# A change to a kernel

A Trainium2 kernel in raw Bass. Each change is traced through the code before it is run; then its result is given, and at the end why.

## The inputs

The reference program's inputs, by name, type and shape:

~~~text
L0_attn_x: float32 [2, 2048, 256]
L0_attn_W_q: float32 [256, 256]
L0_attn_W_k: float32 [256, 256]
L0_attn_W_v: float32 [256, 256]
L0_attn_W_o: float32 [256, 256]
L0_ffn_w_router: float32 [256, 16]
L0_ffn_w_fc: float32 [16, 256, 128]
L0_ffn_w_gate: float32 [16, 256, 128]
L0_ffn_w_proj: float32 [16, 128, 256]
L0_c: float32 [2, 256]
L0_wmod: float32 [256, 1536]
L1_attn_Wq: float32 [256, 256]
L1_attn_Wk: float32 [256, 256]
L1_attn_Wv: float32 [256, 256]
L1_attn_Wo: float32 [256, 256]
L1_ffn_W_qkv: float32 [256, 768]
L1_ffn_b_qkv: float32 [768]
L1_ffn_W_gate: float32 [256, 8]
L1_ffn_b_gate: float32 [8]
L1_ffn_W_experts: float32 [8, 256, 256]
L1_ffn_b_experts: float32 [8, 256]
L1_c: float32 [2, 256]
L1_wmod: float32 [256, 1536]
~~~

## The kernel

This version passes the check below. Parts that the changes do not touch are left out, as marked.

~~~python
from collections import namedtuple
from contextlib import ExitStack
import numpy as np
import concourse.bass as bass
from concourse import mybir
ALU = mybir.AluOpType
ACT = mybir.ActivationFunctionType
AX = mybir.AxisListType
F32 = mybir.dt.float32
BF16 = mybir.dt.bfloat16
F32R = mybir.dt.float32r
I32 = mybir.dt.int32
U32 = mybir.dt.uint32
ds = bass.ds
P = 128
B, T, D = 2, 2048, 256
NH, HD = 16, 16
NT = B * T // P
TPB = T // P
G = 512
TPG = G // P
GPB = T // G
KH = D // P
HG = 4
NHG = NH // HG
AUG = HD + 1
# ... lines 27 to 31 left out
XROWS = SHIFT0 + LOROWS
HROWS = 64
PAIRS = 2
# ... lines 35 to 38 left out
EPS_LN, EPS_LIN = 1e-5, 1e-6
HALF = D // 2
NHH = NH // KH
# ... lines 42 to 63 left out
def load_and_modulate(nc, m, io):
    with ExitStack() as ctx:
        sb, pb, sem = allocators(ctx, nc, "mod")
# ... lines 67 to 74 left out
        rows = pb("mod_rows", [P, 2 * B, 512])
# ... lines 76 to 160 left out
    sb, pb, sem = allocators(ctx, nc, tag)
# ... lines 162 to 189 left out
        for half in range(KH):
# ... lines 191 to 195 left out
def ln_shift(nc, act, m, ln, n, b, layer, which, h_free=lambda: None, slot=0):
    act.wait_ge(ln.zT_ready, n + 1)
    h_free()
    for half in range(KH):
        shift = m.modv[:, layer, 2 * which, half, ds(b, 1)]
        scale = m.modv[:, layer, 2 * which + 1, half, ds(b, 1)]
# ... lines 202 to 204 left out
    sb, pb, sem = allocators(ctx, nc, tag)
# ... lines 206 to 216 left out
def split_store(sync, io, sp, n, b, q, paired):
    for a in range(4):
        sync.wait_ge(sp.lo_ready, n * 4 + a + 1)
        r = a % 2
        for part, (dram, row0) in enumerate((((io.q_hi, 0), (io.q_lo, NSHIFT)), ((io.k_hi, 0), (io.k_lo, 0)))[a // 2]):
            rows = dram[ds(b, 1)].rearrange("a h c t -> (a h) c t")[:, row0:row0 + HD, ds(q * G, G)]
# ... lines 223 to 226 left out
            sync.dma_start(dst, sp.parts[:, a, part].bitcast(F32)).then_inc(sp.stored, 16)
def store_values(sync, io, va, v_copied, v_stored, n, b, q):
    sync.wait_ge(v_copied, n * 2 + 2)
    for g in range(NHG):
        dst = io.v_rows[ds(b, 1), g].rearrange("a p t n -> (a p) t n")[:, ds(q * TPG, TPG)]
        sync.dma_start(dst, va[:, :, g * VROW:(g + 1) * VROW]).then_inc(v_stored, 16)
def project_layer0(nc, m, io):
    with ExitStack() as ctx:
        sb, pb, sem = allocators(ctx, nc, "qkv0")
        ln, sp = ln_buffers(ctx, nc, "qkv0", ring=2), split_buffers(ctx, nc, "qkv0")
        w_qk = sb("w_qk", [P, KH, 4 * P])
        w_v = sb("w_v", [P, KH, D])
        cos, sin = sb("cos", [P, T]), sb("sin", [P, T])
        prod = sb("prod", [P, 4, G])
        va = sb("va", [P, TPG, NH * AUG])
        qk_ps = pb("qk_ps", [P, 4, G])
        v_ps = pb("v_ps", [P, TPG, D])
        loaded, ones_set = sem("loaded"), sem("ones_set")
        qk_ready, v_ready, v_copied, v_stored = sem("qk_ready"), sem("v_ready"), sem("v_copied"), sem("v_stored")
# ... lines 246 to 248 left out
        def _(sync):
            sync.dma_start(w_qk[:], io.l0_wqk).then_inc(loaded, 16)
            sync.dma_start(w_v[:], io.l0_wv).then_inc(loaded, 16)
            sync.dma_start(cos[:], io.cos).then_inc(loaded, 16)
            sync.dma_start(sin[:], io.sin).then_inc(loaded, 16)
# ... lines 254 to 258 left out
            sync.wait_ge(v_stored, B * GPB * 16 * NHG)
            sync.wait_ge(sp.stored, B * GPB * 16 * 4 * NPART)
        @block.gpsimd
        def _(pool):
            nc.gpsimd.memset(va[:].rearrange("p t (h c) -> p (t h) c", c=AUG)[:, :, HD:AUG], 1.0).then_inc(ones_set, 1)
        @block.vector
        def _(dve):
# ... lines 266 to 268 left out
            dve.wait_ge(loaded, 64)
            dve.wait_ge(m.x_loaded[1], 16)
            with dve.Fori(0, B) as b:
                with dve.Fori(0, GPB) as q:
# ... lines 273 to 277 left out
                    for a in range(2):
                        dve.wait_ge(qk_ready, n * 4 + 2 * a + 2)
                        dve.wait_ge(sp.whole_ready, n * 4 + 2 * a)
                        for r, (src, by) in enumerate(((0, c), (1, s), (0, s), (1, c))):
                            nc.vector.tensor_tensor(prod[:, r], qk_ps[:, 2 * a + src], by, ALU.mult).then_inc(prod_ready, 1)
# ... lines 283 to 285 left out
                        nc.vector.tensor_tensor(sp.whole[:, 2 * a + 1], prod[:, 2], prod[:, 3], ALU.add).then_inc(sp.whole_ready, 1)
# ... lines 287 to 289 left out
        def _(act):
# ... lines 291 to 293 left out
            with act.Fori(0, B) as b:
                with act.Fori(0, GPB) as q:
# ... lines 296 to 301 left out
                    act.wait_ge(v_stored, n * (16 * NHG))
                    for pair in range(2):
# ... lines 304 to 306 left out
                        nc.scalar.activation(dst, src, ACT.Copy).then_inc(v_copied, 1)
# ... lines 308 to 310 left out
        def _(pe):
            ln_tensor(nc, pe, m, ln, 0)
            pe.wait_ge(loaded, 64)
            with pe.Fori(0, B * GPB // 2) as i:
                for slot in range(2):
# ... lines 316 to 325 left out
                    pe.wait_ge(v_copied, n * 2)
# ... lines 327 to 341 left out
def softmax_attention(nc, m, io, tag, zero_slots=False):
    with ExitStack() as ctx:
        sb, pb, sem = allocators(ctx, nc, tag)
# ... lines 345 to 358 left out
        o_ps = pb("o_ps", [P, G])
# ... lines 360 to 363 left out
        s_ready, exp_done, pv_done = sem("s_ready"), sem("exp_done"), sem("pv_done")
# ... lines 365 to 367 left out
        o_copied, inv_ready = sem("o_copied"), sem("inv_ready")
# ... lines 369 to 385 left out
        def load_q(eng, it, j):
            for half in range(2):
                row = half * HROWS
                for row0, rows, dram in ((0, HD, q_hi), (HD, HD, q_hi), (SHIFT0, LOROWS, q_lo)):
                    src = dram[ds(it, 1), j // GPB, half].rearrange("a c p t -> (a c) p t")
                    eng.dma_start(q_raw[row + row0:row + row0 + rows, j % QR],
                                  src[:, :, (j % GPB) * G:(j % GPB + 1) * G]).then_inc(q_loaded[j % QR], 16)
        def load_k(eng, it, g):
            for half in range(2):
                row = half * HROWS
                for row0, dram in ((0, k_hi), (HD, k_lo), (SHIFT0 + NSHIFT, k_hi)):
                    src = dram[ds(it, 1), g, half].rearrange("a c p t -> (a c) p t")
                    eng.dma_start(k_raw[row + row0:row + row0 + HD, g % 2], src).then_inc(k_loaded[g % 2], 16)
        def load_v(eng, it, g):
            eng.dma_start(v_sb[:, g % 2], vd[ds(it, 1), g].rearrange("a p t n -> (a p) t n")).then_inc(v_loaded[g % 2], 16)
        def store_shift(eng, n, j):
# ... lines 402 to 404 left out
            for part in range(NSHIFT):
                for half in range(2):
# ... lines 407 to 409 left out
                    eng.dma_start(dst, src[part:part + 1, half]).then_inc(shift_stored, 16)
        @block.sync
        def _(sync):
# ... lines 413 to 430 left out
            for r in range(QR):
                sync.wait_ge(q_loaded[r], NQ * (B * NHG * GPB // QR + (r < 3)))
# ... lines 433 to 437 left out
        def _(pool):
# ... lines 439 to 441 left out
            if zero_slots:
# ... lines 443 to 445 left out
                pool.wait_ge(exp_done, KT * HG)
# ... lines 447 to 451 left out
        def _(pe):
            def maxima(used, r, j, k, it2):
# ... lines 454 to 460 left out
                pair, tile, part = k // (TPG * GPB), k // GPB % TPG, k % GPB
                for half in range(2):
                    rows = slice(half * HROWS, half * HROWS + XROWS)
# ... lines 464 to 469 left out
            def scores(n, j, u, h, first=False):
                c = n * EXPS + u * HG + h
                if u == 0 and h == 0:
                    pe.wait_ge(shift_stored, NSH * (n + 1))
                if j == 0 and u == 0 and h < SB:
                    if not first:
                        pe.wait_ge(exp_done, n * EXPS)
                else:
                    pe.wait_ge(exp_done, c - SB + 1)
                pair, rows = h // 2, slice(h % 2 * HROWS, h % 2 * HROWS + XROWS)
                nc.tensor.matmul(s_ps[:, (j * EXPS + u * HG + h) % SB], k_sb[rows, j // GPB % 2, pair, u * P:(u + 1) * P],
                                 q_sb[rows, j % QR, pair], start=True, stop=True).then_inc(s_ready, 1)
            def values(n, j, u, it):
                pe.wait_ge(exp_done, n * EXPS + (u + 1) * HG)
                if u == 0:
                    pe.wait_ge(o_copied, n)
                    if j % GPB == 0:
                        g = j // GPB
                        pe.wait_ge(v_loaded[g % 2], 16 * (it * (NG // 2) + g // 2 + 1))
                for h in range(HG):
                    last = nc.tensor.matmul(o_ps[32 * h:32 * h + AUG], v_sb[:, j // GPB % 2, u, h * AUG:(h + 1) * AUG],
                                            probs[:, u % 2, h], start=(u == 0), stop=(u == KT - 1))
                last.then_inc(pv_done, 1)
            def turn_result(n, used, r):
                pe.wait_ge(o_copied, n + 1)
# ... lines 495 to 533 left out
        def _(act):
            def exps(n, j, u, h):
                c = n * EXPS + u * HG + h
                act.wait_ge(s_ready, c + 1)
                nc.scalar.activation(probs[:, u % 2, h], s_ps[:, (j * EXPS + u * HG + h) % SB], ACT.Exp,
                                     scale=float(HD) ** -0.5).then_inc(exp_done, 1)
            def copy_result(n, it, j):
                act.wait_ge(pv_done, (n + 1) * KT)
                act.wait_ge(slot_ready, result_ready(it, j))
                nc.scalar.activation(o_sb[:], o_ps[:], ACT.Copy).then_inc(o_copied, 1)
# ... lines 544 to 557 left out
            act.wait_ge(s_ready, NIT * NB * EXPS + SB)
        @block.vector
        def _(dve):
# ... lines 561 to 563 left out
            def row_maxima(n, j, s, taken):
                if s == 0:
                    dve.wait_ge(slot_taken, taken)
                    for half in range(2):
                        parts = part_max[:, j % 2, :, half].rearrange("p (a c) -> p a c", c=GPB)
                        ins = nc.vector.reduce_max(row_max[:, half * PAIRS * TPG:(half + 1) * PAIRS * TPG], parts, AX.X)
                    ins.then_inc(rowmax_step, 1)
# ... lines 571 to 582 left out
            def divide(n, it, j, used, r):
                heads = max_ps[:, r, 0].rearrange("p (t h c) -> p t h c", t=TPG, h=HG)
                dve.wait_ge(slot_ready, used + 1)
                nc.vector.reciprocal(inv[:], heads[:, :, :, HD]).then_inc(inv_ready, 1)
                dve.wait_ge(inv_ready, n + 1)
                dst = att[:, ds(it, 1), j // GPB, (j % GPB) * TPG:(j % GPB + 1) * TPG].rearrange("p a t (h c) -> p (a t) h c", h=HG)
                nc.vector.tensor_tensor(dst, heads[:, :, :, 0:HD], inv[:].unsqueeze(3).broadcast_to([P, TPG, HG, HD]),
                                        ALU.mult).then_inc(slot_taken, 1)
            nc.vector.memset(o_ps[:], 0.0).then_inc(o_zeroed, 1)
# ... lines 592 to 610 left out
    sb, pb, sem = allocators(ctx, nc, tag)
# ... lines 612 to 621 left out
        for half in range(KH):
# ... lines 623 to 628 left out
        for kh in range(KH):
# ... lines 630 to 633 left out
def wo_scalar(nc, act, wo, n):
    act.wait_ge(wo.a_turned, n + 1)
    act.wait_ge(wo.y_ready, n * 2)
    for half in range(KH):
        nc.scalar.activation(wo.aT[:, half], wo.aT_ps[:, half], ACT.Copy).then_inc(wo.aT_copied, 1)
def wo_vector(nc, dve, m, wo, n, b, layer):
    for pair in range(2):
        dve.wait_ge(wo.y_ready, n * 2 + pair + 1)
        gate = m.gates[:, layer, 0, ds(b, 1)].broadcast_to([P, 2, D])
        nc.vector.tensor_tensor(wo.y[:, 2 * pair:2 * pair + 2], wo.y_ps[:, 2 * pair:2 * pair + 2], gate, ALU.mult).then_inc(wo.y_scaled, 1)
    for pair in range(2):
        dve.wait_ge(wo.y_scaled, n * 2 + pair + 1)
        xs = m.x[:, ds(n * TPG + 2 * pair, 2)]
        nc.vector.tensor_tensor(xs, xs, wo.y[:, 2 * pair:2 * pair + 2], ALU.add).then_inc(wo.x_added, 1)
# ... lines 648 to 650 left out
    sb, pb, sem = allocators(ctx, nc, tag)
# ... lines 652 to 659 left out
def route_vector(nc, dve, m, rt, n, logits_ps, bias=None):
    E = rt.E
    done = [0]
    def step(ins):
        ins.then_inc(rt.step, 1)
# ... lines 665 to 699 left out
def finish_attention0_and_route(nc, m, io):
    with ExitStack() as ctx:
        sb, pb, sem = allocators(ctx, nc, "post0")
        ln, wo, rt = ln_buffers(ctx, nc, "post0"), wo_buffers(ctx, nc, "post0"), route_buffers(ctx, nc, "post0", E0)
        w_router = sb("w_router", [P, KH, E0])
        logits_ps = pb("logits_ps", [P, TPG, E0])
        loaded, z_kept, routed = sem("loaded"), sem("z_kept"), sem("routed")
# ... lines 707 to 709 left out
        def _(sync):
            sync.dma_start(wo.w[:], io.l0_wo).then_inc(wo.w_loaded, 16)
            sync.dma_start(w_router[:], io.w_router).then_inc(loaded, 16)
        LAST = B * GPB - 1
        @block.tensor
        def _(pe):
# ... lines 716 to 728 left out
            pe.wait_ge(loaded, 16)
# ... lines 730 to 738 left out
        def _(act):
            def copy_attention(n):
# ... lines 741 to 743 left out
                nc.scalar.activation(wo.a[:].rearrange("p t (g c) -> p g t c", g=NHG), src, ACT.Copy).then_inc(wo.a_ready, 1)
            def shift_and_keep(n):
                ln_shift(nc, act, m, ln, n, n // GPB, 0, 1, lambda: act.wait_ge(rt.logits_ready, n))
                act.wait_ge(ln.z_ready, n * TPG + TPG)
                nc.scalar.activation(m.z_all[:, ds(n * TPG, TPG)], ln.z[:], ACT.Copy).then_inc(z_kept, 1)
# ... lines 749 to 783 left out
def dispatch(nc, m, io):
    with ExitStack() as ctx:
        sb, pb, sem = allocators(ctx, nc, "disp")
        S = 2 * TPB
# ... lines 788 to 790 left out
        before = [sb(f"before{i}", [P, B, S, E0]) for i in range(2)]
# ... lines 792 to 808 left out
        def _(dve):
            n = [0]
            def step_done(*instructions):
                for ins in instructions:
                    ins.then_inc(step, 1)
# ... lines 814 to 841 left out
        def _(pool):
# ... lines 843 to 850 left out
            pool.wait_ge(rows_put, 16 * B * 2 * TPB)
def run_experts(nc, m, io):
    with ExitStack() as ctx:
        sb, pb, sem = allocators(ctx, nc, "moe")
        ET = B * CAP // P
        NSL = B * CAP
        rows = sb("rows", [P, 2, ET, D])
        w_gf = sb("w_gf", [P, 2, KH, 2 * HID])
        w_pr = sb("w_pr", [P, 2, D])
        hT = sb("hT", [P, KH, NSL])
# ... lines 861 to 864 left out
        loaded = [sem(f"loaded{r}") for r in range(2)]
# ... lines 866 to 871 left out
        def _(sync):
            def load(e, r):
                sync.dma_start(rows[:, r], tiles(io.slot_rows)[ds(e, 1)].rearrange("a p t d -> (a p) t d")).then_inc(loaded[r], 16)
                sync.dma_start(w_gf[:, r], io.w_gate_fc[ds(e, 1)].rearrange("a p k n -> (a p) k n")).then_inc(loaded[r], 16)
                sync.dma_start(w_pr[:, r], io.w_proj[ds(e, 1)].rearrange("a p n -> (a p) n")).then_inc(loaded[r], 16)
# ... lines 877 to 892 left out
        def _(pe):
            def turn(e, i, r):
                pe.wait_ge(loaded[r], 48 * (i + 1))
# ... lines 896 to 900 left out
            def expert(i, r, last_one=False):
# ... lines 902 to 904 left out
                for v in range(2):
                    for kh in range(KH):
                        last = nc.tensor.matmul(gf_ps[:, v], w_gf[:, r, kh, v * HID:(v + 1) * HID], hT[:, kh],
# ... lines 908 to 924 left out
        def _(act):
            def shift(e):
                act.wait_ge(turned, e + 1)
                act.wait_ge(gf_ready, e * 2)
                for half in range(KH):
                    for b in range(B):
                        cols = slice(b * CAP, (b + 1) * CAP)
                        nc.scalar.activation(hT[:, half, cols], rT_ps[:, half, cols], ACT.Identity,
                                             bias=m.modv[:, 0, 2, half, b:b + 1],
                                             scale=m.modv[:, 0, 3, half, b:b + 1]).then_inc(h_ready, 1)
# ... lines 935 to 944 left out
        def _(dve):
            with dve.Fori(0, E0 // 2) as i:
                for r in range(2):
# ... lines 948 to 951 left out
                    nc.vector.tensor_tensor(hid[:], act_gate[:], gf_ps[:, 1], ALU.mult).then_inc(hid_ready, 1)
                    dve.wait_ge(stored[r], i * 16)
                    for b in range(B):
                        dve.wait_ge(y_ready, e * 2 + b + 1)
                        gate = m.gates[:, 0, 1, b].unsqueeze(1).broadcast_to([P, 2, D])
                        nc.vector.tensor_tensor(y[:, r, 2 * b:2 * b + 2], y_ps[:, 2 * b:2 * b + 2], gate, ALU.mult).then_inc(y_scaled, 1)
def linear_attention(nc, m, io):
    with ExitStack() as ctx:
        sb, pb, sem = allocators(ctx, nc, "lin")
        ln = ln_buffers(ctx, nc, "lin")
        HV = NHH * AUG
        HW = P // HG
        qk_ps = pb("qk_ps", [P, 4, G])
        kv_ps = pb("kv_ps", [P, 2 * D])
        o_ps = pb("o_ps", [P, NHG, P])
# ... lines 967 to 977 stand in the diff
        kv_state = sb("kv_state", [P, 2, NHH, HW])
        o_sb = sb("o_sb", [P, NHG, P])
        den = sb("den", [P, NH])
        got = sb("got", [P, TPG, 2, D])
        rows_in = [sem(f"rows_in{t}") for t in range(TPG)]
# ... lines 983 to 989 stand in the diff
        st_ready, st_masked, st_added, den_step = sem("st_ready"), sem("st_masked"), sem("st_added"), sem("den_step")
        block = ctx.enter_context(nc.Block())
        TB1 = TPB + 1
# ... lines 993 to 1000 stand in the diff
            nc.gpsimd.memset(va[:].rearrange("p r (h c) -> p (r h) c", c=AUG)[:, :, HD:AUG], 1.0).then_inc(ones_set, 1)
            for tile in range(NT):
                t = tile % TPG
                if t == 0 and tile > 0:
                    pool.wait_ge(row_added, 2 * tile)
                for k in range(2):
                    nc.gpsimd.indirect_dma_start(
                        out=got[:, t, k], out_offset=None, in_=io.slot_out,
                        in_offset=bass.IndirectOffsetOnAxis(ap=m.get_at[:, tile // TPB, k, tile % TPB:tile % TPB + 1], axis=0),
                        bounds_check=SLOTS - 1, oob_is_err=False).then_inc(rows_in[t], 16)
        Q_HALVES, K_HALVES = (0, 1), (2, 3)
        @block.tensor
# ... lines 1013 to 1024 stand in the diff
                for g in range(NHG):
                    last = nc.tensor.transpose(turn_ps[:, g], o_sb[:, g], m.ident[:])
                last.then_inc(o_turned, 1)
            def project(halves):
                for a in halves:
                    for kh in range(KH):
                        last = nc.tensor.matmul(qk_ps[:, a], w_qk[:, kh, a * P:(a + 1) * P], ln.hT[:, kh],
# ... lines 1032 to 1038 stand in the diff
            with pe.Fori(0, B) as b:
                with pe.Fori(0, GPB) as q:
                    n = group_of(b, q)
# ... lines 1042 to 1084 stand in the diff
                        if half == 0:
                            pe.wait_ge(st_added, b * TB1 + q * TPG + TPG + 1)
                        else:
                            pe.wait_ge(wo.a_ready, (n + 1) * TPG)
                        for t in range(TPG):
                            last = nc.tensor.transpose(ln.zT[:, half, t * P:(t + 1) * P], ln.z[:, t, half * P:(half + 1) * P], m.ident[:])
                    last.then_inc(ln.zT_ready, 1)
                    wo_turn(nc, pe, m, wo, n, n * TPG + TPG)
                    pe.wait_ge(ln.h_ready, (n + 2) * KH)
                    project(K_HALVES)
# ... lines 1095 to 1140 stand in the diff
                        dve.wait_ge(rows_in[t], 32 * (n + 1))
                    else:
                        dve.wait_ge(row_added, n * 2 * TPG + t + 1)
                    x = m.x[:, ds(tile + t, 1)].rearrange("p a d -> p (a d)")
                    p = m.top_p[:, ds(b, 1), k, ds(tile % TPB + t, 1)].rearrange("p a t -> p (a t)")
                    nc.vector.scalar_tensor_tensor(x, got[:, t, k], p, x, ALU.mult, ALU.add).then_inc(row_added, 1)
            def relu(halves, n, first):
                for i, a in enumerate(halves):
                    dve.wait_ge(qk_ready, n * 4 + first + i + 1)
                    nc.vector.tensor_scalar(qkT[:, a], qk_ps[:, a], 0.0, EPS_LIN, ALU.max, ALU.add).then_inc(qk_copied, 1)
            def divide(n, t):
                c = n * TPG + t
                heads = turn_ps.rearrange("p g (h c) -> p (g h) c", c=HW)
                dve.wait_ge(o_turned, c + 1)
                nc.vector.tensor_scalar(den[:], heads[:, :, HD], EPS_LIN, None, ALU.add).then_inc(den_step, 1)
                dve.wait_ge(den_step, c * 2 + 1)
                nc.vector.reciprocal(den[:], den[:]).then_inc(den_step, 1)
                dve.wait_ge(den_step, c * 2 + 2)
                if t == 0:
                    dve.wait_ge(wo.a_turned, n)
                nc.vector.tensor_tensor(wo.a[:, t].rearrange("p (h c) -> p h c", c=HD), heads[:, :, 0:HD],
                                        den[:].unsqueeze(2).broadcast_to([P, NH, HD]), ALU.mult).then_inc(wo.a_ready, 1)
            def group(b, q, last_one=False):
                n = group_of(b, q)
# ... lines 1165 to 1183 stand in the diff
                    nc.vector.tensor_tensor(kv_new[:].rearrange("p a (h c) -> p a h c", c=AUG),
                                            st_ps.rearrange("p (a h c) -> p a h c", a=2, c=AUG),
# ... lines 1186 to 1192 stand in the diff
                        divide(n, t - 1)
                    if t < 2 and not last_one:
                        add_rows(n + 1, b_next, tile, t)
                    if t == 2:
                        if not last_one:
                            dve.wait_ge(row_added, (n + 2) * 2 * TPG)
                        ln_stats(nc, dve, m, ln, n + 1, tile)
                divide(n, TPG - 1)
                relu(K_HALVES, n + 1, 0)
                wo_vector(nc, dve, m, wo, n, b, 1)
            for k in range(2):
                add_rows(0, 0, 0, k)
# ... lines 1205 to 1211 stand in the diff
                    dve.wait_ge(o_ready, b * TPB)
                nc.vector.memset(kv_state[:], 0.0).then_inc(st_added, 1)
                with dve.Fori(0, GPB - (b == B - 1)) as q:
                    group(b, q)
            group(B - 1, GPB - 1, last_one=True)
def project_layer1_ffn(nc, m, io):
    with ExitStack() as ctx:
        sb, pb, sem = allocators(ctx, nc, "ffn1")
        ln, sp, rt = ln_buffers(ctx, nc, "ffn1", ring=2), split_buffers(ctx, nc, "ffn1"), route_buffers(ctx, nc, "ffn1", E1)
# ... lines 1221 to 1223 left out
        va = sb("va", [P, TPG, NH * AUG])
# ... lines 1225 to 1229 left out
        qk_ps = pb("qk_ps", [P, 4, G])
# ... lines 1231 to 1233 left out
        loaded, ones_set = sem("loaded"), sem("ones_set")
        qk_ready, v_ready, v_copied, v_stored = sem("qk_ready"), sem("v_ready"), sem("v_copied"), sem("v_stored")
# ... lines 1236 to 1240 left out
        def _(sync):
            for dst, src in ((w_qkv, io.w_qkv), (b_qk, io.b_qk), (b_v, io.b_v), (w_gate, io.w_gate1), (b_gate, io.b_gate1),
                             (w_exp, io.w_exp), (b_exp, io.b_exp)):
                sync.dma_start(dst[:], src).then_inc(loaded, 16)
            with sync.Fori(0, B) as b:
                with sync.Fori(0, GPB) as q:
                    n = group_of(b, q)
                    store_values(sync, io, va, v_copied, v_stored, n, b, q)
                    split_store(sync, io, sp, n, b, q, paired=False)
            sync.wait_ge(v_stored, B * GPB * 16 * NHG)
            sync.wait_ge(sp.stored, B * GPB * 16 * 4 * NPART)
        @block.gpsimd
        def _(pool):
            nc.gpsimd.memset(va[:].rearrange("p t (h c) -> p (t h) c", c=AUG)[:, :, HD:AUG], 1.0).then_inc(ones_set, 1)
        @block.tensor
        def _(pe):
            ln_tensor(nc, pe, m, ln, 0)
            pe.wait_ge(loaded, 7 * 16)
            with pe.Fori(0, B * GPB // 2) as i:
                for slot in range(2):
                    n = 2 * i + slot
                    hT = ln.hT[:, slot * KH:(slot + 1) * KH]
                    pe.wait_ge(ln.h_ready, n * KH + KH)
                    for t in range(TPG):
                        for kh in range(KH):
                            last = nc.tensor.matmul(logits_ps[:, t], hT[:, kh, t * P:(t + 1) * P], w_gate[:, kh],
# ... lines 1267 to 1285 left out
                    pe.wait_ge(v_copied, n * 2 + 2)
# ... lines 1287 to 1303 left out
        def _(act):
            act.wait_ge(loaded, 7 * 16)
# ... lines 1306 to 1308 left out
            with act.Fori(0, B) as b:
                with act.Fori(0, GPB) as q:
# ... lines 1311 to 1314 left out
                    for a in range(4):
                        act.wait_ge(qk_ready, n * 4 + a + 1)
                        nc.scalar.activation(sp.whole[:, a], qk_ps[:, a], ACT.Identity, bias=b_qk[:, a:a + 1]).then_inc(sp.whole_ready, 1)
# ... lines 1318 to 1321 left out
                    nc.scalar.activation(combT[:], combT_ps, ACT.Copy).then_inc(combT_copied, 1)
# ... lines 1323 to 1325 left out
        def _(dve):
            ln_stats(nc, dve, m, ln, 0, 0)
            ln_normalize(nc, dve, m, ln, 0, 0, lambda: None)
            dve.wait_ge(loaded, 7 * 16)
            dve.wait_ge(ones_set, 1)
            with dve.Fori(0, B) as b:
                with dve.Fori(0, GPB) as q:
# ... lines 1333 to 1335 left out
                    for k in range(2):
                        nc.vector.tensor_tensor(shares[:, k], rt.hot[:, k],
                                                rt.top[:, :, k:k + 1].broadcast_to([P, TPG, E1]), ALU.mult).then_inc(share_ready, 1)
                    dve.wait_ge(share_ready, n * 2 + 2)
                    nc.vector.tensor_tensor(comb[:], shares[:, 0], shares[:, 1], ALU.add).then_inc(comb_ready, 1)
                    dve.wait_ge(v_stored, n * (16 * NHG))
                    for pair in range(2):
                        dve.wait_ge(v_ready, n * 2 + pair + 1)
                        for t in (2 * pair, 2 * pair + 1):
                            ins = nc.vector.tensor_tensor(va[:, t].rearrange("p (h c) -> p h c", c=AUG)[:, :, 0:HD],
                                                          v_ps[:, t].rearrange("p (h c) -> p h c", c=HD),
                                                          b_v[:].rearrange("p (h c) -> p h c", c=HD), ALU.add)
                        ins.then_inc(v_copied, 1)
# ... lines 1349 to 1352 left out
                    for t in range(TPG):
# ... lines 1354 to 1359 left out
                        for e in range(E1):
# ... lines 1361 to 1363 left out
                            nc.vector.scalar_tensor_tensor(acc[:, t], qk_ps[:, e // 2, (e % 2) * D:(e % 2 + 1) * D], comb[:, t, e:e + 1],
                                                           acc[:, t], ALU.mult, ALU.add).then_inc(acc_step, 1)
                    dve.wait_ge(acc_step, (n + 1) * TPG * NACC)
                    gate = m.gates[:, 1, 1, ds(b, 1)].broadcast_to([P, TPG, D])
                    nc.vector.tensor_tensor(acc_g[:], acc[:], gate, ALU.mult).then_inc(gated, 1)
                    dve.wait_ge(gated, n + 1)
                    xs = m.x[:, ds(n * TPG, TPG)]
                    nc.vector.tensor_tensor(xs, xs, acc_g[:], ALU.add).then_inc(x_added, 1)
                    dve.wait_ge(x_added, n + 1)
def add_attention_and_store(nc, m, io):
    with ExitStack() as ctx:
        sb, pb, sem = allocators(ctx, nc, "end")
# ... lines 1376 to 1380 left out
        def _(dve):
            for n in range(B * GPB):
# ... lines 1383 to 1386 left out
                for t in range(TPG):
                    ins = nc.vector.tensor_tensor(scaled[:, n % 2, t].rearrange("p (g c) -> p g c", g=NHG), src[:, t],
                                                  m.gates[:, 1, 1, b].rearrange("p (g c) -> p g c", g=NHG), ALU.mult)
                ins.then_inc(y_scaled, 1)
                dve.wait_ge(y_scaled, n + 1)
                xs = m.x[:, n * TPG:(n + 1) * TPG]
                nc.vector.tensor_tensor(xs, xs, scaled[:, n % 2], ALU.add).then_inc(y_added, 1)
# ... lines 1394 to 1401 left out
def declare_state(nc, ctx):
    sb, _, sem = allocators(ctx, nc, "all")
# ... lines 1404 to 1407 left out
    m.ident, m.ident_b = sb("ident", [P, P]), sb("ident_b", [P, P], BF16)
    m.triu, m.triu_b = sb("triu", [P, P]), sb("triu_b", [P, P], BF16)
# ... lines 1410 to 1412 left out
    m.top_p, m.top_e = sb("top_p", [P, B, 2, TPB]), sb("top_e", [P, B, 2, TPB])
    m.get_at = sb("get_at", [P, B, 2, TPB], I32)
    m.chosen = sb("chosen", [P, B, 2, TPB, E0], BF16)
    return m
def build_program(nc, tensors, out):
    dram = lambda name, shape, dt=F32: nc.dram_tensor(name, shape, dt).ap()
    io = named(out=out, **tensors,
               q_hi=dram("q_hi", [B, NH, HD, T]), q_lo=dram("q_lo", [B, NH, LOROWS, T]),
               k_hi=dram("k_hi", [B, NH, HD, T]), k_lo=dram("k_lo", [B, NH, HD, T]),
               shift=dram("shift", [P, CUTS]),
               v_rows=dram("v_rows", [B, NHG, P, TPB, VROW]),
               slot_rows=dram("slot_rows", [SLOTS, D]), slot_out=dram("slot_out", [SLOTS, D]))
    with ExitStack() as ctx:
# ... lines 1426 to 1428 left out
        with nc.sbuf_tensor("z_all", [P, NT, D], F32) as z_all:
            m.z_all = z_all
            with nc.sbuf_tensor("att0", [P, B, NHG, TPB, HG * HD], F32) as att:
# ... lines 1432 to 1437 left out
        with nc.sbuf_tensor("att1", [P, B, NHG, TPB, HG * HD], F32) as att:
# ... lines 1439 to 1441 left out
def host_layout(inputs):
    f = lambda name: np.ascontiguousarray(inputs[name])
    halves = lambda w: np.ascontiguousarray(w.reshape(KH, P, -1).transpose(1, 0, 2))
    pairs = lambda w: w.reshape(NH, HD // 2, 2, D).transpose(2, 0, 1, 3).reshape(D, D)
    pos = np.arange(T, dtype=np.float32)[None, :]
    freq = np.exp(np.float32(-np.log(10000.0)) * np.arange(0, HD, 2, dtype=np.float32) / np.float32(HD)).astype(np.float32)
    angle = np.tile(freq, NH)[:, None] * pos
    pi = np.arange(P)
    out = {
        "x": f("L0_attn_x").reshape(B * T, D),
        "c_t": np.stack([f("L0_c").T.reshape(KH, P, B), f("L1_c").T.reshape(KH, P, B)]).transpose(2, 0, 1, 3),
        "wmod": np.stack([halves(f("L0_wmod")), halves(f("L1_wmod"))], axis=1),
        "l0_wqk": halves(np.concatenate([pairs(f("L0_attn_W_q")), pairs(f("L0_attn_W_k"))]).T),
        "l0_wv": halves(f("L0_attn_W_v").T),
        "l0_wo": halves(f("L0_attn_W_o").T),
        "w_router": halves(f("L0_ffn_w_router")),
        "w_gate_fc": np.concatenate([f("L0_ffn_w_gate").reshape(E0, KH, P, HID), f("L0_ffn_w_fc").reshape(E0, KH, P, HID)],
# ... lines 1459 to 1465 stand in the diff
        "b_v": np.broadcast_to(f("L1_ffn_b_qkv")[2 * D:], (P, D)),
        "w_gate1": halves(f("L1_ffn_W_gate")),
        "b_gate1": np.broadcast_to(f("L1_ffn_b_gate"), (P, E1)),
        "w_exp": halves(f("L1_ffn_W_experts").transpose(1, 0, 2).reshape(D, E1 * D)),
        "b_exp": f("L1_ffn_b_experts"),
# ... lines 1471 to 1476 stand in the diff
    }
    return {k: np.ascontiguousarray(v) for k, v in out.items()}
def kernel(**inputs):
    import concourse.bacc as _bacc
    from concourse.bass_utils import run_bass_kernel_spmd as _run
    nc = _bacc.Bacc("TRN2", target_bir_lowering=False, num_devices=1)
    arrays = host_layout({k: np.asarray(v) for k, v in inputs.items()})
    tensors = {name: nc.dram_tensor(f"in_{name}", a.shape, mybir.dt.from_np(a.dtype), kind="ExternalInput").ap()
               for name, a in arrays.items()}
    build_program(nc, tensors, nc.dram_tensor("out", [B * T, D], F32, kind="ExternalOutput").ap())
    r = _run(nc, [{f"in_{k}": v for k, v in arrays.items()}], core_ids=[0])
    return r.results[0]["out"].reshape(B, T, D)
~~~

## The check

Each version is built for the chip and then run in the instruction-level simulator with its race detector on. The run must end, and the outputs must be finite and agree with the reference within bounds. A version can fail by a data race, a semaphore race, a deadlock, NaN or inf, wrong values, a read of memory that it has not written, or a refusal by the build. The simulator fills memory that was never written with NaN and refuses most reads of bytes that still belong to an earlier tile. The race detector takes semaphore waits and drains, with what follows from them, as order. Queue order serves between TensorE's matmuls and transposes, except in the row-tile case below; on another engine it does not order a compute instruction's write after an earlier compute instruction's read, whatever the distance. It also counts as data races, when nothing orders them, two engines on one PSUM bank and 32-partition quadrant, reads included; two matmuls from different row tiles of one tiling mode into one bank and quadrant; and two Pool instructions in which different Q7 cores both read or both write the same 16 partitions, the cores being counted from each operand's start partition. A wait on an engine's compute instruction covers its earlier compute instructions. Most reads of SBUF or PSUM bytes last written under another tensor's name are refused, padding included.

## Change 1, to the kernel above

~~~diff
--- before.py
+++ after.py
@@ -967,11 +967,11 @@
         st_ps = ln.zT[:, 0, 0:NH * AUG]
         turn_ps = ln.zT[:, 1].rearrange("p (g n) -> p g n", n=P)
         wo = wo_buffers(ctx, nc, "lin", qk_ps[:, 0:2], ln.zT[:].rearrange("p a n -> p (a n)").rearrange("p (t d) -> p t d", d=D))
-        w_qk, w_kv = sb("w_qk", [P, KH, 2 * D]), sb("w_kv", [P, KH, 2 * D])
-        head_of = sb("head_of", [P, NHH])
+        w_qk, w_v = sb("w_qk", [P, KH, 2 * D]), sb("w_v", [P, KH, D])
+        head_of, parity = sb("head_of", [P, NHH]), sb("parity", [P, 2])
         qkT = sb("qkT", [P, 4, G])
-        q_wide = sb("q_wide", [P, 2, 2, NHH, P])
-        masked = sb("masked", [P, 2, NHH, P])
+        q_one = sb("q_one", [P, 2, 2, G])
+        masked = sb("masked", [P, 2, 2, NHH, P])
         k_tok = sb("k_tok", [P, 2, D])
         va = sb("va", [P, 2, NH * AUG])
         kv_new = sb("kv_new", [P, 2, HV])
@@ -983,7 +983,7 @@
         row_added = sem("row_added")
         loaded, ones_set = sem("loaded"), sem("ones_set")
         qk_ready, qk_copied = sem("qk_ready"), sem("qk_copied")
-        wide_ready = (sem("wide_ready0"), sem("wide_ready1"))
+        one_ready, state_read = sem("one_ready"), sem("state_read")
         kv_ready, k_copied, v_copied = sem("kv_ready"), sem("k_copied"), sem("v_copied")
         o_copied, o_turned = sem("o_copied"), sem("o_turned")
         s_ready, masked_ready, o_ready = sem("s_ready"), sem("masked_ready"), sem("o_ready")
@@ -993,8 +993,9 @@
         @block.sync
         def _(sync):
             sync.dma_start(w_qk[:], io.l1_wqk).then_inc(loaded, 16)
-            sync.dma_start(w_kv[:], io.l1_wkv).then_inc(loaded, 16)
+            sync.dma_start(w_v[:], io.l1_wv).then_inc(loaded, 16)
             sync.dma_start(head_of[:], io.head_of).then_inc(loaded, 16)
+            sync.dma_start(parity[:], io.parity).then_inc(loaded, 16)
             sync.dma_start(wo.w[:], io.l1_wo).then_inc(loaded, 16)
         @block.gpsimd
         def _(pool):
@@ -1013,12 +1014,37 @@
         def _(pe):
             def tokens_kv(n, t):
                 c = n * TPG + t
+                tok = slice(t * P, (t + 1) * P)
                 pe.wait_ge(k_copied, c)
                 pe.wait_ge(v_copied, c)
                 for kh in range(KH):
-                    last = nc.tensor.matmul(kv_ps[:], ln.hT[:, kh, t * P:(t + 1) * P], w_kv[:, kh],
-                                            start=(kh == 0), stop=(kh == KH - 1))
+                    nc.tensor.matmul(kv_ps[:, 0:D], ln.hT[:, kh, tok], w_v[:, kh], start=(kh == 0), stop=(kh == KH - 1))
+                if t == 0:
+                    pe.wait_ge(qk_copied, n * 4 + 2)
+                for half in range(2):
+                    last = nc.tensor.transpose(kv_ps[:, D + half * P:D + (half + 1) * P], qkT[:, 2 + half, tok], m.ident[:])
                 last.then_inc(kv_ready, 1)
+            def scores(n, t):
+                tok = slice(t * P, (t + 1) * P)
+                if t == 0:
+                    pe.wait_ge(qk_copied, n * 4 + 4)
+                    pe.wait_ge(one_ready, n * 2 + 2)
+                else:
+                    pe.wait_ge(masked_ready, (n * TPG + t) * 2)
+                for half in range(2):
+                    for r in range(HG):
+                        rows = slice(32 * r, 32 * r + 32)
+                        last = nc.tensor.matmul(qk_ps[:, r, half * 2 * P:(half + 1) * 2 * P], qkT[rows, 2 + half, tok],
+                                                q_one[rows, half, :, tok], start=True, stop=True, skip_group_check=True)
+                    last.then_inc(s_ready, 1)
+            def values(c, t, half):
+                pe.wait_ge(masked_ready, c * 2 + half + 1)
+                for g in (2 * half, 2 * half + 1):
+                    for h in range(HG):
+                        hh = g * HG + h
+                        last = nc.tensor.matmul(o_ps[HW * h:HW * h + AUG, g], va[:, t % 2, hh * AUG:(hh + 1) * AUG],
+                                                masked[:, t % 2, half, g % 2 * HG + h], start=False, stop=True, skip_group_check=True)
+                return last
             def turn_sums(c):
                 pe.wait_ge(o_copied, c + 1)
                 pe.wait_ge(wo.a_ready, c)
@@ -1032,7 +1058,7 @@
                                                 start=(kh == 0), stop=(kh == KH - 1))
                     last.then_inc(qk_ready, 1)
             ln_tensor(nc, pe, m, ln, 0)
-            pe.wait_ge(loaded, 64)
+            pe.wait_ge(loaded, 80)
             pe.wait_ge(ones_set, 1)
             pe.wait_ge(ln.h_ready, KH)
             project(K_HALVES)
@@ -1042,43 +1068,34 @@
                     pe.wait_ge(wo.aT_copied, n * KH)
                     project(Q_HALVES)
                     tokens_kv(n, 0)
+                    scores(n, 0)
                     for t in range(TPG):
                         c = n * TPG + t
                         tok = slice(t * P, (t + 1) * P)
-                        if t == 0:
-                            pe.wait_ge(qk_copied, n * 4 + 4)
-                        for half in range(2):
-                            pe.wait_ge(wide_ready[half], c + 1)
-                            for g in range(2):
-                                last = nc.tensor.matmul(qk_ps[:, 2 * half + g], qkT[:, 2 + half, tok],
-                                                        q_wide[:, t % 2, half, g * HG:(g + 1) * HG].rearrange("p h n -> p (h n)"),
-                                                        start=True, stop=True)
-                            last.then_inc(s_ready, 1)
                         if t + 1 < TPG:
                             tokens_kv(n, t + 1)
-                        if t > 0:
-                            turn_sums(c - 1)
-                        pe.wait_ge(o_copied, c)
-                        pe.wait_ge(st_added, b * TB1 + q * TPG + t + 1)
+                        pe.wait_ge(k_copied, c + 1)
                         pe.wait_ge(v_copied, c + 1)
-                        for g in range(NHG):
-                            half, h0 = g // 2, g % 2 * HG
-                            nc.tensor.matmul(o_ps[:, g], kv_state[:, half, h0:h0 + HG].rearrange("p h c -> p (h c)"),
-                                             qkT[:, half, tok], start=True, stop=False, skip_group_check=True)
-                            if g % 2 == 0:
-                                pe.wait_ge(masked_ready, c * 2 + half + 1)
-                            for h in range(HG):
-                                hh = g * HG + h
-                                last = nc.tensor.matmul(o_ps[HW * h:HW * h + AUG, g], va[:, t % 2, hh * AUG:(hh + 1) * AUG],
-                                                        masked[:, half, h0 + h], start=False, stop=True, skip_group_check=True)
-                        last.then_inc(o_ready, 1)
-                        pe.wait_ge(k_copied, c + 1)
+                        pe.wait_ge(st_masked, c)
                         if t == 0:
                             pe.wait_ge(wo.y_scaled, n * 2)
                         for half in range(2):
                             last = nc.tensor.matmul(st_ps[:, half * HV:(half + 1) * HV], k_tok[:, t % 2, half * HALF:(half + 1) * HALF],
                                                     va[:, t % 2, half * HV:(half + 1) * HV], start=True, stop=True)
                         last.then_inc(st_ready, 1)
+                        if t > 0:
+                            turn_sums(c - 1)
+                        pe.wait_ge(o_copied, c)
+                        pe.wait_ge(st_added, b * TB1 + q * TPG + t + 1)
+                        for g in range(NHG):
+                            half, h0 = g // 2, g % 2 * HG
+                            last = nc.tensor.matmul(o_ps[:, g], kv_state[:, half, h0:h0 + HG].rearrange("p h c -> p (h c)"),
+                                                    qkT[:, half, tok], start=True, stop=False, skip_group_check=True)
+                        last.then_inc(state_read, 1)
+                        values(c, t, 0)
+                        if t + 1 < TPG:
+                            scores(n, t + 1)
+                        values(c, t, 1).then_inc(o_ready, 1)
                     turn_sums(n * TPG + TPG - 1)
                     pe.wait_ge(ln.z_ready, (n + 2) * TPG)
                     for half in range(KH):
@@ -1095,46 +1112,39 @@
                     wo_project(nc, pe, wo, n)
         @block.scalar
         def _(act):
-            def widen(t):
-                for h in range(NHH):
-                    ins = nc.scalar.activation(q_wide[:, t % 2, 1, h], qkT[:, 1, t * P:(t + 1) * P], ACT.Copy, scale=head_of[:, h:h + 1])
-                ins.then_inc(wide_ready[1], 1)
+            def part_heads(n):
+                for half in range(2):
+                    act.wait_ge(qk_copied, n * 4 + 3 + half)
+                    for one in range(2):
+                        ins = nc.scalar.activation(q_one[:, half, one], qkT[:, half], ACT.Copy, scale=parity[:, one:one + 1])
+                    ins.then_inc(one_ready, 1)
             def copy_sums(c):
                 act.wait_ge(o_ready, c + 1)
                 act.wait_ge(o_turned, c)
                 nc.scalar.activation(o_sb[:], o_ps[:], ACT.Copy).then_inc(o_copied, 1)
             act.wait_ge(ones_set, 1)
-            act.wait_ge(loaded, 64)
+            act.wait_ge(loaded, 80)
             ln_root(nc, act, m, ln, 0)
             ln_shift(nc, act, m, ln, 0, 0, 1, 0)
             with act.Fori(0, B) as b:
                 with act.Fori(0, GPB) as q:
                     n = group_of(b, q)
                     b_next, _ = next_group(b, q)
-                    act.wait_ge(qk_copied, n * 4 + 4)
-                    widen(0)
+                    part_heads(n)
                     for t in range(TPG):
                         c = n * TPG + t
                         act.wait_ge(kv_ready, c + 1)
                         nc.scalar.activation(va[:, t % 2].rearrange("p (h c) -> p h c", c=AUG)[:, :, 0:HD],
-                                             kv_ps[:, D:2 * D].rearrange("p (h c) -> p h c", c=HD), ACT.Copy).then_inc(v_copied, 1)
+                                             kv_ps[:, 0:D].rearrange("p (h c) -> p h c", c=HD), ACT.Copy).then_inc(v_copied, 1)
+                        nc.scalar.activation(k_tok[:, t % 2], kv_ps[:, D:2 * D], ACT.Copy).then_inc(k_copied, 1)
                         if t > 0:
                             copy_sums(c - 1)
-                        if t + 1 < TPG:
-                            widen(t + 1)
                     ln_root(nc, act, m, ln, n + 1)
                     copy_sums(n * TPG + TPG - 1)
                     ln_shift(nc, act, m, ln, n + 1, b_next, 1, 0)
                     wo_scalar(nc, act, wo, n)
         @block.vector
         def _(dve):
-            def widen(t):
-                nc.vector.tensor_tensor(q_wide[:, t % 2, 0],
-                                        qkT[:, 0, t * P:(t + 1) * P].unsqueeze(1).broadcast_to([P, NHH, P]),
-                                        head_of[:].unsqueeze(2).broadcast_to([P, NHH, P]), ALU.mult).then_inc(wide_ready[0], 1)
-            def tokens_k(n, t):
-                dve.wait_ge(v_copied, n * TPG + t + 1)
-                nc.vector.tensor_scalar(k_tok[:, t % 2], kv_ps[:, 0:D], 0.0, EPS_LIN, ALU.max, ALU.add).then_inc(k_copied, 1)
             def add_rows(n, b, tile, k):
                 for t in range(TPG):
                     if k == 0:
@@ -1165,19 +1175,14 @@
                 b_next, tile = next_group(b, q)
                 dve.wait_ge(o_ready, n * TPG)
                 relu(Q_HALVES, n, 2)
-                dve.wait_ge(qk_copied, n * 4 + 3)
-                widen(0)
-                tokens_k(n, 0)
                 for t in range(TPG):
                     c = n * TPG + t
                     for half in range(2):
                         dve.wait_ge(s_ready, c * 2 + half + 1)
-                        nc.vector.tensor_tensor(masked[:, half],
-                                                qk_ps[:, 2 * half:2 * half + 2].rearrange("p g (h n) -> p (g h) n", n=P),
-                                                m.triu[:].unsqueeze(1).broadcast_to([P, NHH, P]), ALU.mult).then_inc(masked_ready, 1)
-                    if t + 1 < TPG:
-                        widen(t + 1)
-                        tokens_k(n, t + 1)
+                        nc.vector.tensor_tensor(masked[:, t % 2, half].rearrange("p (r e) n -> p r e n", e=2),
+                                                qk_ps[:, :, half * 2 * P:(half + 1) * 2 * P].rearrange("p r (e n) -> p r e n", n=P),
+                                                m.triu[:].unsqueeze(1).unsqueeze(1).broadcast_to([P, HG, 2, P]),
+                                                ALU.mult).then_inc(masked_ready, 1)
                     if t == TPG - 1:
                         ln_normalize(nc, dve, m, ln, n + 1, tile, lambda: None)
                     dve.wait_ge(st_ready, c + 1)
@@ -1186,7 +1191,7 @@
                                             head_of[:].unsqueeze(1).unsqueeze(3).broadcast_to([P, 2, NHH, AUG]),
                                             ALU.mult).then_inc(st_masked, 1)
                     dve.wait_ge(st_masked, c + 1)
-                    dve.wait_ge(o_ready, c + 1)
+                    dve.wait_ge(state_read, c + 1)
                     state = kv_state[:, :, :, 0:AUG]
                     nc.vector.tensor_tensor(state, state, kv_new[:].rearrange("p a (h c) -> p a h c", c=AUG), ALU.add).then_inc(st_added, 1)
                     if t > 0:
@@ -1205,7 +1210,7 @@
             dve.wait_ge(row_added, 2 * TPG)
             ln_stats(nc, dve, m, ln, 0, 0)
             ln_normalize(nc, dve, m, ln, 0, 0, lambda: None)
-            dve.wait_ge(loaded, 64)
+            dve.wait_ge(loaded, 80)
             relu(K_HALVES, 0, 0)
             for b in range(B):
                 if b:
@@ -1459,7 +1464,7 @@
                                     axis=3).transpose(0, 2, 1, 3),
         "w_proj": f("L0_ffn_w_proj"),
         "l1_wqk": halves(np.concatenate([f("L1_attn_Wq"), f("L1_attn_Wk")]).T),
-        "l1_wkv": halves(np.concatenate([f("L1_attn_Wk"), f("L1_attn_Wv")]).T),
+        "l1_wv": halves(f("L1_attn_Wv").T),
         "l1_wo": halves(f("L1_attn_Wo").T),
         "w_qkv": halves(f("L1_ffn_W_qkv")),
         "b_qk": f("L1_ffn_b_qkv")[:2 * D].reshape(4, P).T,
@@ -1471,6 +1476,7 @@
         "ident": np.eye(P, dtype=np.float32),
         "triu": (pi[:, None] <= pi[None, :]).astype(np.float32),
         "iota": np.tile(np.arange(E0, dtype=np.float32), (P, 1)),
+        "parity": (pi[:, None] // HD % 2 == np.arange(2)[None, :]).astype(np.float32),
         "head_of": (pi[:, None] // HD == np.arange(NHH)[None, :]).astype(np.float32),
         "cos": np.cos(angle).astype(np.float32),
         "sin": np.sin(angle).astype(np.float32),
~~~

### Trace

1. The diff, hunk by hunk.
 - Buffers: `w_kv` becomes `w_v`. `parity` [P,2], `q_one` [P,2,2,G] and a doubled `masked` [P,2,2,NHH,P] appear, and `q_wide` goes.
 - Semaphores: `wide_ready` goes; `one_ready` and `state_read` come.
 - Loads: `w_v` and `parity` are loaded, so five DMAs instead of four.
 - PE helpers: `tokens_kv` fills `kv_ps[:, 0:D]` with V and transposes K into `kv_ps[:, D:]`. `scores` uses 32-row operands and writes `qk_ps[:, r, half*256:...]`. `values` accumulates into `o_ps`.
 - The `loaded` waits rise to 80.
 - PE loop: the state update moves ahead, the four state products are issued together, then `values`, the next `scores`, and `values` again.
 - ACT: `part_heads` replaces `widen`, and ACT now copies `k_tok`.
 - DVE: `widen` and `tokens_k` go. `masked` reads all four banks per half, and the state add waits on `state_read`.
 - Host: `l1_wv` and `parity` arrays.

2. Loads. Five DMAs of 16 give 80, and PE, ACT and DVE wait for 80. `parity` and `w_v` are therefore complete before `part_heads` and `tokens_kv` read them. `parity` is 1 where the partition's head index is even (column 0) or odd (column 1), shape [P,2], and a `[P,1]` scale is legal on ScalarE. Closed.

3. PSUM space. `qk_ps` has 4 slots of 512 fp32, each 2048 bytes, so one bank per index r. `kv_ps` takes one bank, `o_ps` with 4*128 fp32 takes one, and `ln.zT` appears as two halves of 512. The bank structure is unchanged.

4. `kv_ps`. Are V and transposed K safe together in one bank? V's pair finishes before the transposes, and nothing accumulates afterwards. At c=0 the waits are `k_copied` 0, `v_copied` 0 and `qk_copied` 2. The K relus in the prologue supply 1 and 2, so `qkT[:, 2:4]` is written. At c=1 PE waits for `k_copied` 1 and `v_copied` 1, and both ACT reads are then complete. K is already rectified with EPS in `qkT`, so ACT's plain Copy is right. Closed by those waits.

5. `k_tok` and `va` reuse. ACT fills slot 0 at c=2 after `kv_ready` 3. `tokens_kv(n, 2)` is issued in trip t=1, after trip 0's state product and both `values` calls, so their reads are covered by that increment. Trip 3 repeats this for slot 1.

6. `q_one`. ACT writes it after `qk_copied` n*4+3 and n*4+4. `one_ready` reaches 2 for n=0, the value `scores(0,0)` awaits. For n=1 ACT has already passed `copy_sums(3)`, which waits for `o_ready` 4, after every score of group 0. Closed.

7. Row tiles. In `scores`, r selects partitions 32r to 32r+31 of both operands and output bank r. Do two row tiles meet in one bank? Bank 0 sees only row tile 0 in both halves, bank 1 only row tile 1, and so on to bank 3. That rule is kept. Operand starts 0, 32, 64 and 96 match the Trainium skill's TensorE page.

8. DVE against PE in these banks. PE runs for half=0: r=0..3 writing `qk_ps[:, r, 0:256]`, then `last.then_inc(s_ready, 1)`. It proceeds directly to half=1: r=0..3 writing `qk_ps[:, r, 256:512]`, then the second increment. No wait stands between them. At c=0, `s_ready` reaches 1 after half 0. DVE's line is `dve.wait_ge(s_ready, c * 2 + half + 1)`, so a wait for 1. It then reads `qk_ps[:, :, 0:256]`, which is banks 0 to 3 over all 128 partitions. Is the half=1 write ordered with that read? DVE has no wait for 2 before the read, and PE has no wait for `masked_ready` before the half=1 matmuls. Different columns do not help: the Trainium skill's PSUM page says that two engines on one bank and quadrant collide even at disjoint columns. The old code used banks `2 * half + g`, so half 1 went to banks 2 and 3 while DVE read 0 and 1; that separation is gone. At c=5 the same pair stands at `s_ready` 11 and 12, and at the last trip likewise. This is a bank conflict on every trip.

9. The next score group against the previous reads. `scores(n, 1)` waits for `masked_ready` 2, both reads of c=0. DVE reaches 2 from `s_ready` 2, already issued. That direction is ordered and does not cover step 8.

10. `masked` slots. DVE writes slot 0 at c=2 after `divide` of c=0 in trip 1, which waits for `o_turned` 1. `turn_sums(0)` waits for `o_copied` 1, which follows `o_ready` 1 and therefore both `values(0, ...)`. Closed.

11. `o_ps` accumulation. All four state products `g=0..3` use `start=True` before any `values`. `o_ps` is one bank, and each start clears the written bits over the whole bank in the four quadrants. After g=3 only columns 384 to 511 have set bits. `values(c, t, 0)` with `start=False` on g=0 and 1 therefore overwrites the state product, and g=2 in `values(c, t, 1)` does the same. Formerly each g accumulated immediately after its own start. At c=0 the state is 0 and nothing is lost; from c=1 the earlier tokens' sums vanish for 12 of the 16 heads. This is a second fault: finite wrong values.

12. State update. `state_read` rises once per c after the four reads of `kv_state`, and DVE adds after c+1. The next reads wait for `st_added`: for b=0, q=0, t=1 that is 2, being the memset plus one add. `st_ps` is rewritten after `st_masked` c. Closed.

13. Deadlock. PE at c needs `k_copied` and `v_copied` c+1 (from ACT after `kv_ready` c+1, already issued), `o_copied` c, and `wo.a_ready` c-1 from the divide of c-2. DVE needs `st_ready` c+1, issued before PE waits for `st_added` of the previous trip. No cycle shows in the printed lines.

14. Weighing. Step 8 has two engines on the same four banks with no ordering edge, first at c=0, and is met by the race detector on any schedule. Step 11 gives wrong outputs only from c=1, seen at the comparison. The forecast is a data race by PSUM bank conflict between the half=1 scores and DVE's masking of half 0.

Verdict before the run: it fails with a data race (chance of passing: 2 in 100).

### Result

The version failed with a data race.

~~~text
PsumBankConflict: PSUM bank conflict (core 0): DVE READ(lin_qk_ps) and the earlier PE WRITE(lin_qk_ps) both use PSUM bank 2, partitions 0-31, and nothing orders them: the earlier instruction is PE instruction #7160 and engine DVE is only synchronized with PE instructions through #7159.
Prior Instruction I-19065 :  PE Matmult out=[dt.float32@lin_qk_ps_set+256:[[2048, 128], [1, 256]]] in=[dt.float32@lin_q_one_set+1024:[[2048, 32], [512, 2], [1, 128]], dt.float32@lin_qkT_set+1536:[[2048, 32], [1, 128]]] start_tensor_calc=True stop_tensor_calc=True tile_size=(32, 128) tile_position=(0, 0) 
Current Instruction I-19528 : DVE TensorTensor wait:S[lin_s_ready]>=R[DVE_tmp_19525] out=[dt.float32@lin_masked_set:[[4096, 128], [1, 1024]]] in=[dt.float32@lin_qk_ps_set:[[2048, 128], [512, 4], [1, 256]], dt.float32@all_triu_set:[[128, 128], [0, 4], [0, 2], [1, 128]]] op=AluOpType.mult  update:S[lin_masked_ready]++1
~~~

## Trying a fix

Step 8: PE #7160 (I-19065), tile_position=(0, 0) at +256, is half 1's r=0 `scores` write; DVE's I-19528 masks half 0, ordered only through #7159. Both halves must precede the first read. Step 11's `start` flags and an unordered `kv_new` rewrite after trip 0 are mended too.

~~~diff
--- before.py
+++ after.py
@@ -1091,5 +1091,5 @@
                             half, h0 = g // 2, g % 2 * HG
                             last = nc.tensor.matmul(o_ps[:, g], kv_state[:, half, h0:h0 + HG].rearrange("p h c -> p (h c)"),
-                                                    qkT[:, half, tok], start=True, stop=False, skip_group_check=True)
+                                                    qkT[:, half, tok], start=(g == 0), stop=False, skip_group_check=True)
                         last.then_inc(state_read, 1)
                         values(c, t, 0)
@@ -1179,5 +1179,5 @@
                     c = n * TPG + t
                     for half in range(2):
-                        dve.wait_ge(s_ready, c * 2 + half + 1)
+                        dve.wait_ge(s_ready, c * 2 + 2)
                         nc.vector.tensor_tensor(masked[:, t % 2, half].rearrange("p (r e) n -> p r e n", e=2),
                                                 qk_ps[:, :, half * 2 * P:(half + 1) * 2 * P].rearrange("p r (e n) -> p r e n", n=P),
@@ -1187,4 +1187,5 @@
                         ln_normalize(nc, dve, m, ln, n + 1, tile, lambda: None)
                     dve.wait_ge(st_ready, c + 1)
+                    dve.wait_ge(st_added, b * TB1 + q * TPG + t + 1)
                     nc.vector.tensor_tensor(kv_new[:].rearrange("p a (h c) -> p a h c", c=AUG),
                                             st_ps.rearrange("p (a h c) -> p a h c", a=2, c=AUG),
~~~

DVE masks only after both halves; the next `scores` already waits for both maskings. With `start=(g == 0)`, one clear opens `o_ps`; g=1..3 overwrite clear bits and `values` adds to every product. `st_added` at b*17+q*4+t+1 counts memsets and earlier adds, so `kv_new` is rewritten after its last read. Each awaited increment is issued earlier, so no cycle appears. The remaining risk is a hidden ordering gap in the left-out helpers. Chance of passing: 87 in 100.

The patched version passed the check.

The pass confirms that the `s_ready` wait removes the conflict of step 8. It does not prove the `start` or `st_added` edits, which no run tested alone, and there was no chip run. The patch cures the fault. It gives up the overlap of half 0's masking with half 1's scores. "Both halves must precede the first read" is too strong: PE could instead hold half 1 until half 0 is masked.

## Why change 1 failed

The rule is that two engines may not be on one PSUM bank and quadrant unless a wait or a drain orders them. It comes from the check, and the Trainium skill's PSUM page agrees that disjoint columns still collide. Before the change each half had two banks of its own, so one increment per half was enough.

Two further rules decide the faults found by reading. By the same page, `start=True` clears the written bits of the whole bank in the quadrants written, so in `o_ps`, with the four state products issued before any `values`, only the first may carry it. And DVE's queue order does not order its write of `kv_new` after its own earlier read. Formerly PE waited for `st_added` before the state product, and so `st_ready` carried that order to DVE.

A chip run would be exposed to the bank conflict too: the page reports error 1004 and wrong reads when the accesses overlap.

The trace in hindsight. The forecast before the run was right, and step 8 decided it by naming the exact pair. Step 11's second fault is sound, but no run showed it: the patched version has `start=(g == 0)` and so lacks it. Step 12 checked `kv_state` and `st_ps` but passed over `kv_new`. With the state product moved ahead of PE's `st_added` wait, DVE's `kv_new` write at t=1 has no printed order after the t=0 add's read. The writes of the other trips follow `divide`'s `den_step` waits, which cover the add before them. No run showed this likely third fault, a second race, and the patched version adds `dve.wait_ge(st_added, ...)` for it. The failing run settles only step 8's question.

To carry over. When a PSUM layout changes so that sub-steps split columns rather than banks, check that the semaphore releasing a reader on another engine follows every write to each bank and quadrant it reads, unless the later writes wait for that reader. When several accumulation groups become open at once in one bank and quadrant, recheck which one may carry `start=True`. When an instruction moves ahead of a wait, recheck every order that the wait carried to other engines.
